# A change to a kernel

A Trainium2 kernel in Tile for eight cores. Each change is traced through the code before it is run; then its result is given, and at the end why.

## The reference

~~~python
import numpy as np
import jax
import jax.numpy as jnp
def _softmax(x, axis=-1):
    return jax.nn.softmax(x, axis=axis)
def _gelu(x):
    return jax.nn.gelu(x, approximate=True)
def _silu(x):
    return jax.nn.silu(x)
def _sigmoid(x):
    return jax.nn.sigmoid(x)
def _layernorm(x, axis=-1, eps=1e-05):
    m = jnp.mean(x, axis=axis, keepdims=True)
    v = jnp.var(x, axis=axis, keepdims=True)
    return (x - m) / jnp.sqrt(v + eps)
def _scatter_add(tgt, idx, src, axis=0):
    return tgt.at[idx].add(src)
def _segment_sum(src, seg, n):
    return jax.ops.segment_sum(src, seg, n)
kernel_name = 'mk_adj_ffn_d1_adj_r2_facdbe'
def setup_float32(seed: int=0):
    np.random.seed(seed)
    _w = jnp.asarray
    def _rec_inputs():
        import jax
        import jax.numpy as jnp
        _gk = jax.random.key(0)
        x = -8.776e-05 + 1 * jax.random.normal(jax.random.fold_in(_gk, 1), (10000, 128), jnp.float32)
        _a = jax.random.bernoulli(jax.random.fold_in(_gk, 2), 0.0004, (10000, 10000))
        _a = jnp.logical_or(_a, jnp.eye(10000, dtype=bool))
        _af = _a.astype(jnp.float32)
        _af = _af * jax.random.uniform(jax.random.fold_in(_gk, 3), (10000, 10000), jnp.float32, 0.05, 1)
        adj = _af
        return (x, adj)
    x, adj = _rec_inputs()
    def _L0_gnn_setup():
        import jax, jax.numpy as jnp
        import numpy as np
        N_USER = 10000
        N_ITEM = 10000
        HID = 128
        key = jax.random.key(0)
        k1, k2, k3, k4, k5, k6, k7 = jax.random.split(key, 7)
        scale = 1.0 / np.sqrt(HID)
        return {'user_feat': jax.random.normal(k1, (N_USER, HID), dtype=jnp.float32), 'item_feat': jax.random.normal(k2, (N_ITEM, HID), dtype=jnp.float32), 'adj': jax.random.uniform(k3, (N_USER, N_ITEM), dtype=jnp.float32), 'W_item': jax.random.uniform(k4, (HID, HID), dtype=jnp.float32, minval=-scale, maxval=scale), 'b_item': jax.random.uniform(k5, (HID,), dtype=jnp.float32, minval=-scale, maxval=scale), 'W_user': jax.random.uniform(k6, (HID, HID), dtype=jnp.float32, minval=-scale, maxval=scale), 'b_user': jax.random.uniform(k7, (HID,), dtype=jnp.float32, minval=-scale, maxval=scale)}
    _L0_gnn_all = _L0_gnn_setup()
    _L0_gnn_in = {k: v for k, v in _L0_gnn_all.items() if k in ('item_feat', 'W_item', 'b_item', 'W_user', 'b_user')}
    del _L0_gnn_all
    def _L0_ffn_setup():
        import jax, jax.numpy as jnp
        import numpy as np
        TOP_K = 2
        LN_EPS = 1e-05
        key = jax.random.key(0)
        ks = jax.random.split(key, 8)
        B, S, D, E, H = (16, 512, 128, 8, 512)
        x = jax.random.normal(ks[0], (B, S, D), dtype=jnp.float32)
        Wr = jax.random.normal(ks[1], (D, E), dtype=jnp.float32) * 0.1
        br = jnp.zeros((E,), dtype=jnp.float32)
        ln_g = jnp.ones((E, D), dtype=jnp.float32)
        ln_b = jnp.zeros((E, D), dtype=jnp.float32)
        W1 = jax.random.normal(ks[2], (E, D, H), dtype=jnp.float32) * (1.0 / np.sqrt(D))
        b1 = jnp.zeros((E, H), dtype=jnp.float32)
        W2 = jax.random.normal(ks[3], (E, H, D), dtype=jnp.float32) * (1.0 / np.sqrt(H))
        b2 = jnp.zeros((E, D), dtype=jnp.float32)
        return {'x': x, 'Wr': Wr, 'br': br, 'ln_g': ln_g, 'ln_b': ln_b, 'W1': W1, 'b1': b1, 'W2': W2, 'b2': b2}
    _L0_ffn_all = _L0_ffn_setup()
    _L0_ffn_in = {k: v for k, v in _L0_ffn_all.items() if k in ('Wr', 'br', 'ln_g', 'ln_b', 'W1', 'b1', 'W2', 'b2')}
    del _L0_ffn_all
    return {'x': x, 'adj': adj, 'L0_gnn_item_feat': _L0_gnn_in['item_feat'], 'L0_gnn_W_item': _L0_gnn_in['W_item'], 'L0_gnn_b_item': _L0_gnn_in['b_item'], 'L0_gnn_W_user': _L0_gnn_in['W_user'], 'L0_gnn_b_user': _L0_gnn_in['b_user'], 'L0_ffn_Wr': _L0_ffn_in['Wr'], 'L0_ffn_br': _L0_ffn_in['br'], 'L0_ffn_ln_g': _L0_ffn_in['ln_g'], 'L0_ffn_ln_b': _L0_ffn_in['ln_b'], 'L0_ffn_W1': _L0_ffn_in['W1'], 'L0_ffn_b1': _L0_ffn_in['b1'], 'L0_ffn_W2': _L0_ffn_in['W2'], 'L0_ffn_b2': _L0_ffn_in['b2']}
def reference_float32(x, adj, L0_gnn_item_feat, L0_gnn_W_item, L0_gnn_b_item, L0_gnn_W_user, L0_gnn_b_user, L0_ffn_Wr, L0_ffn_br, L0_ffn_ln_g, L0_ffn_ln_b, L0_ffn_W1, L0_ffn_b1, L0_ffn_W2, L0_ffn_b2):
    import jax
    import jax.numpy as jnp
    def _L0_gnn_ref(user_feat, item_feat, adj, W_item, b_item, W_user, b_user):
        import jax, jax.numpy as jnp
        import numpy as np
        N_USER = 10000
        N_ITEM = 10000
        HID = 128
        h = item_feat @ W_item.T + b_item
        b = user_feat @ W_user.T + b_user
        return jax.nn.relu(adj @ h + b)
    def _L0_ffn_ref(x, Wr, br, ln_g, ln_b, W1, b1, W2, b2):
        import jax, jax.numpy as jnp
        import numpy as np
        TOP_K = 2
        LN_EPS = 1e-05
        B, S, D = x.shape
        N = B * S
        xt = x.reshape(N, D)
        logits = xt @ Wr + br
        probs = jax.nn.softmax(logits, axis=-1)
        top_p, top_idx = jax.lax.top_k(probs, TOP_K)
        weights = top_p / top_p.sum(axis=-1, keepdims=True)
        mu = xt.mean(axis=-1, keepdims=True)
        var = ((xt - mu) ** 2).mean(axis=-1, keepdims=True)
        xn = (xt - mu) * jax.lax.rsqrt(var + LN_EPS)
        xe = xn[None, :, :] * ln_g[:, None, :] + ln_b[:, None, :]
        h = jax.nn.gelu(jnp.einsum('end,edh->enh', xe, W1) + b1[:, None, :], approximate=False)
        y = jnp.einsum('enh,ehd->end', h, W2) + b2[:, None, :]
        y_tok = jnp.transpose(y, (1, 0, 2))
        sel = jnp.take_along_axis(y_tok, top_idx[:, :, None], axis=1)
        out = (weights[:, :, None] * sel).sum(axis=1)
        return out.reshape(B, S, D)
    x = x + _L0_gnn_ref(_layernorm(x, axis=-1), L0_gnn_item_feat, adj, L0_gnn_W_item, L0_gnn_b_item, L0_gnn_W_user, L0_gnn_b_user)
    x = x + _L0_ffn_ref(_layernorm(x, axis=-1)[None], L0_ffn_Wr, L0_ffn_br, L0_ffn_ln_g, L0_ffn_ln_b, L0_ffn_W1, L0_ffn_b1, L0_ffn_W2, L0_ffn_b2)[0]
    return x
_drawn_inputs = setup_float32
def setup_float32(seed=0):
    import zlib
    import numpy as np
    out = dict(_drawn_inputs(seed))
    spreads = {'L0_ffn_br': (0.0, 0.1),
     'L0_ffn_ln_g': (1.0, 0.2),
     'L0_ffn_ln_b': (0.0, 0.1),
     'L0_ffn_b1': (0.0, 0.1),
     'L0_ffn_b2': (0.0, 0.1)}
    factors = {}
    for name, (base, spread) in spreads.items():
        noise = np.random.default_rng([zlib.crc32(name.encode()), seed]).standard_normal(out[name].shape)
        drawn = base * np.exp(spread * noise) if base else spread * noise
        out[name] = jnp.asarray(drawn.astype(out[name].dtype))
    for name, factor in factors.items():
        out[name] = (out[name] * factor).astype(out[name].dtype)
    return out
def setup_inputs():
    return {k: jnp.asarray(v).astype(jnp.bfloat16) for k, v in setup_float32(0).items()}
def reference(**inputs):
    out = reference_float32(**{k: v.astype(jnp.float32) for k, v in inputs.items()})
    return jax.tree.map(lambda v: v.astype(jnp.bfloat16), out)
~~~

## The kernel

This version passes the check below.

~~~python
import concourse.bass as bass
from concourse import mybir
from concourse.masks import make_identity
BF = mybir.dt.bfloat16
F32 = mybir.dt.float32
U32 = mybir.dt.uint32
ACTF = mybir.ActivationFunctionType
OP = mybir.AluOpType
ET = mybir.EngineType
ALL = ("core_a", "core_b", "hbm")
NR = 1250
NRAW = 3
NAT = 2
P = 125
NCH = 10
NB = 39
GW = NB * 64
REM = 4 * GW
D = 128
E = 8
H = 512
EPS = 1e-5
def input_shard_spec():
    return {"x": (ALL, None), "adj": (ALL, None)}
def kernel(tc, ins, outs):
    nc = tc.nc
    x, adj, item = ins["x"], ins["adj"], ins["L0_gnn_item_feat"]
    w_item, b_item = ins["L0_gnn_W_item"], ins["L0_gnn_b_item"]
    w_user, b_user = ins["L0_gnn_W_user"], ins["L0_gnn_b_user"]
    wr, br = ins["L0_ffn_Wr"], ins["L0_ffn_br"]
    ln_g, ln_b = ins["L0_ffn_ln_g"], ins["L0_ffn_ln_b"]
    w1, b1, w2, b2 = ins["L0_ffn_W1"], ins["L0_ffn_b1"], ins["L0_ffn_W2"], ins["L0_ffn_b2"]
    out = outs[0]
    adj_v = adj[:, :].rearrange("(p c) j -> p c j", c=NCH)
    with (
        tc.sbuf_pool(name="const", bufs=1) as cp,
        tc.sbuf_pool(name="work", bufs=3) as wp,
        tc.sbuf_pool(name="small", bufs=2) as sp,
        tc.psum_pool(name="zp", bufs=2) as zp,
        tc.psum_pool(name="hp", bufs=2) as hp,
        tc.psum_pool(name="yp", bufs=2) as yp,
        tc.psum_pool(name="mp", bufs=2) as mp,
        tc.manual_schedule(engines={ET.PE, ET.Activation, ET.DVE, ET.SP, ET.Pool}),
    ):
        raws = [cp.tile([128, 4, GW], BF, name=f"raw{i}") for i in range(NRAW)]
        ats = [cp.tile([128, NB, 128, 2], BF, name=f"at{i}") for i in range(NAT)]
        for i in range(NRAW):
            (nc.vector if i < 2 else nc.gpsimd).memset(raws[i][:, 3, :], 0.0)
        itm = cp.tile([128, NB, 258], BF, name="itm")
        nc.gpsimd.memset(itm[:, :, 0:1], 1.0)
        nc.gpsimd.memset(itm[:, :, 257:258], 1.0)
        ident = cp.tile([128, 128], BF, name="ident")
        make_identity(nc, ident[:])
        def load_item(b0, b1):
            for g in range(4):
                nc.sync.dma_start(
                    out=itm[32 * g : 32 * g + 32, b0:b1, 1:257],
                    in_=item[g * GW + 64 * b0 : g * GW + 64 * b1, :].rearrange("(b r q) d -> r b (q d)", r=32, q=2),
                )
        def load(c, b0=0, b1=NB):
            r = raws[c % NRAW]
            for g in range(4):
                s = adj_v[:, c, g * GW + 64 * b0 : g * GW + 64 * b1]
                nc.sync.dma_start(
                    out=r[32 * g : 32 * g + 32, 0:3, 64 * b0 : 64 * b1], in_=s[0:96].rearrange("(t u) j -> u t j", u=32)
                )
                nc.sync.dma_start(out=r[32 * g : 32 * g + 29, 3, 64 * b0 : 64 * b1], in_=s[96:125])
        def transp(c, t, b0=0, b1=NB):
            v = ats[c % NAT][:].bitcast(F32).rearrange("p b u o -> p b (u o)")
            nc.vector.transpose(
                v[:, b0:b1, 32 * t : 32 * t + 32], raws[c % NRAW][:, t, 64 * b0 : 64 * b1].bitcast(F32)
            )
        xs = cp.tile([P, NCH, D], BF, name="xs")
        nc.scalar.dma_start(out=xs[:], in_=x[:, :].rearrange("(p c) d -> p c d", c=NCH))
        wi_n = cp.tile([128, 128], BF, name="wi_n")
        nc.scalar.dma_start(out=wi_n[:], in_=w_item[:, :])
        wu_n = cp.tile([128, 128], BF, name="wu_n")
        nc.scalar.dma_start(out=wu_n[:], in_=w_user[:, :])
        arem = cp.tile([P, NCH, 16], BF, name="arem")
        nc.scalar.dma_start(out=arem[:], in_=adj_v[:, :, REM : REM + 16])
        itr = cp.tile([16, 130], BF, name="itr")
        nc.gpsimd.memset(itr[:, 0:1], 1.0)
        nc.gpsimd.memset(itr[:, 129:130], 0.0)
        nc.scalar.dma_start(out=itr[:, 1:129], in_=item[REM : REM + 16, :])
        bi_bc = cp.tile([128, D], BF, name="bi_bc")
        nc.scalar.dma_start(out=bi_bc[:], in_=b_item[:].partition_broadcast(128))
        bu_bc = cp.tile([128, D], BF, name="bu_bc")
        nc.scalar.dma_start(out=bu_bc[:], in_=b_user[:].partition_broadcast(128))
        br_bc = cp.tile([128, E], BF, name="br_bc")
        nc.scalar.dma_start(out=br_bc[:], in_=br[:].partition_broadcast(128))
        wr_s = cp.tile([128, E], BF, name="wr_s")
        nc.scalar.dma_start(out=wr_s[:], in_=wr[:, :])
        b2_s = cp.tile([E, D], BF, name="b2_s")
        nc.scalar.dma_start(out=b2_s[:], in_=b2[:, :])
        lng_n = cp.tile([E, D], BF, name="lng_n")
        nc.scalar.dma_start(out=lng_n[:], in_=ln_g[:, :])
        lnb_n = cp.tile([E, D], BF, name="lnb_n")
        nc.scalar.dma_start(out=lnb_n[:], in_=ln_b[:, :])
        b1_t = cp.tile([128, E, 4], BF, name="b1_t")
        nc.scalar.dma_start(out=b1_t[:], in_=b1[:, :].rearrange("e (p c) -> p e c", c=4))
        HB = 20
        load_item(0, HB)
        load(0, 0, HB)
        load_item(HB, NB)
        load(0, HB, NB)
        w1_s = cp.tile([128, E, H], BF, name="w1_s")
        nc.sync.dma_start(out=w1_s[:], in_=w1[:, :, :].rearrange("e d h -> d e h"))
        w2_s = cp.tile([128, E, 4, D], BF, name="w2_s")
        nc.sync.dma_start(out=w2_s[:], in_=w2[:, :, :].rearrange("e (p c) d -> p e c d", c=4))
        for c in range(1, NRAW):
            load(c)
        iota8 = cp.tile([128, E], F32, name="iota8")
        nc.gpsimd.iota(iota8[:], [[1, E]], base=0, channel_multiplier=0, allow_small_or_imprecise_dtypes=True)
        mhalf = cp.tile([128, NCH], F32, name="mhalf")
        nc.gpsimd.memset(mhalf[:], -0.5)
        def mtile(shape, dt):
            return mp.tile(shape, dt, name="m")
        wiT = cp.tile([128, 128], BF, name="wiT")
        wuT = cp.tile([128, 128], BF, name="wuT")
        lngT = cp.tile([128, E], F32, name="lngT")
        lnbT = cp.tile([128, E], BF, name="lnbT")
        for dst, src, k in ((wiT, wi_n, 128), (wuT, wu_n, 128), (lngT, lng_n, E), (lnbT, lnb_n, E)):
            ps = mtile([128, 128], BF)
            nc.tensor.transpose(ps[:, :k], src[:], ident[:k, :k])
            nc.scalar.copy(dst[:], ps[:, :k])
        aremT = cp.tile([16, NCH, 128], BF, name="aremT")
        for c0 in (0, 5):
            ps = mtile([16, 5, 128], BF)
            for c in range(5):
                nc.tensor.transpose(ps[:, c, :P], arem[:, c0 + c, :], ident[:P, :P])
            nc.scalar.copy(aremT[:, c0 : c0 + 5, :P], ps[:, :, :P])
        st0 = cp.tile([P, NCH, 6], F32, name="st0")
        mv0 = cp.tile([P, NCH, 2], F32, name="mv0")
        for c in range(NCH):
            nc.vector.bn_stats(st0[:, c, :], xs[:, c, :])
        for c in range(NCH):
            nc.vector.bn_aggr(mv0[:, c, :], st0[:, c, :])
        r0 = cp.tile([P, NCH], F32, name="r0")
        nc.gpsimd.tensor_scalar(out=r0[:], in0=mv0[:, :, 1], scalar1=EPS, scalar2=None, op0=OP.add)
        nc.gpsimd.tensor_tensor(out=r0[:], in0=r0[:], in1=mhalf[:P, :], op=OP.pow)
        for t in range(4):
            transp(0, t, 0, HB)
        ub = cp.tile([P, NCH, D], F32, name="ub")
        def user_part(c):
            xf = sp.tile([P, D], F32, name="xf")
            nc.gpsimd.tensor_scalar(
                out=xf[:], in0=xs[:, c, :], scalar1=mv0[:, c, 0:1], scalar2=r0[:, c : c + 1],
                op0=OP.subtract, op1=OP.mult,
            )
            hl = sp.tile([P, 2, D], BF, name="hl0")
            nc.gpsimd.tensor_copy(hl[:, 0, :], xf[:])
            nc.gpsimd.tensor_tensor(out=hl[:, 1, :], in0=xf[:], in1=hl[:, 0, :], op=OP.subtract)
            ps = mtile([128, 2, 128], BF)
            for i in range(2):
                nc.tensor.transpose(ps[:, i, :P], hl[:, i, :], ident[:P, :P])
            xT = sp.tile([128, 2, P], BF, name="xT0")
            nc.scalar.copy(xT[:], ps[:, :, :P])
            pu = mtile([P, D], F32)
            for i in range(2):
                nc.tensor.matmul(pu[:], xT[:, i, :], wuT[:], start=(i == 0), stop=(i == 1))
            nc.vector.tensor_tensor(out=ub[:, c, :], in0=pu[:], in1=bu_bc[:P, :], op=OP.add)
        w1p = cp.tile([128, E, 4, 128], BF, name="w1p")
        b1p = cp.tile([128, E * 4], F32, name="b1p")
        def prep_w1(e):
            wv = w1_s[:, e, :].rearrange("d (p c) -> d c p", c=4)
            nc.gpsimd.tensor_scalar(
                out=w1p[:, e, :, :], in0=wv, scalar1=lngT[:, e : e + 1], scalar2=None, op0=OP.mult
            )
        def prep_b1():
            pb = mtile([128, E * 4], F32)
            for e in range(E):
                wv = w1_s[:, e, :].rearrange("d (p c) -> d c p", c=4)
                for k in range(4):
                    nc.tensor.matmul(pb[:, 4 * e + k : 4 * e + k + 1], wv[:, k, :], lnbT[:, e : e + 1], start=True, stop=True)
            nc.vector.tensor_tensor(out=b1p[:], in0=pb[:], in1=b1_t[:].rearrange("p e c -> p (e c)"), op=OP.add)
        zs = [None] * NCH
        def agg_gen(c):
            z = zp.tile([P, 130], F32, name="z")
            zs[c] = z
            at = ats[c % NAT]
            nc.tensor.matmul(z[:, :], aremT[:, c, :P], itr[:], start=True, stop=False)
            for b in range(NB):
                nc.tensor.matmul(z[:, 0:129], at[:, b, 0:P, 0], itm[:, b, 0:129], start=False, stop=False)
                yield
                nc.tensor.matmul(z[:, 1:130], at[:, b, 0:P, 1], itm[:, b, 129:258], start=False, stop=(b == NB - 1))
                yield
        def take(g, n):
            if g is None:
                return
            for _ in range(n):
                if next(g, 0) == 0:
                    return
        outb = cp.tile([128, NCH, D], BF, name="outb")
        S = [dict() for _ in range(NCH)]
        def post0(c):
            s, z = S[c], zs[c]
            hl = s["hl"] = sp.tile([P, 2, D], BF, name="hl")
            nc.scalar.copy(hl[:, 0, :], z[:, 1:129])
            rs = sp.tile([P, 1], F32, name="rs")
            nc.vector.tensor_scalar(out=rs[:], in0=z[:, 0:1], scalar1=z[:, 129:130], scalar2=None, op0=OP.add)
            nc.vector.tensor_tensor(out=hl[:, 1, :], in0=z[:, 1:129], in1=hl[:, 0, :], op=OP.subtract)
            t0 = s["t0"] = sp.tile([P, D], F32, name="t0")
            nc.gpsimd.tensor_scalar(out=t0[:], in0=bi_bc[:P, :], scalar1=rs[:], scalar2=None, op0=OP.mult)
            nc.gpsimd.tensor_tensor(out=t0[:], in0=t0[:], in1=ub[:, c, :], op=OP.add)
        def post1(c):
            s = S[c]
            ps = mtile([128, 2, 128], BF)
            for i in range(2):
                nc.tensor.transpose(ps[:, i, :P], s["hl"][:, i, :], ident[:P, :P])
            zT = s["zT"] = sp.tile([128, 2, P], BF, name="zT")
            nc.scalar.copy(zT[:], ps[:, :, :P])
        def post2(c):
            s = S[c]
            pre = mtile([P, D], F32)
            for i in range(2):
                nc.tensor.matmul(pre[:], s["zT"][:, i, :], wiT[:], start=(i == 0), stop=(i == 1))
            t = sp.tile([P, D], F32, name="t")
            nc.vector.tensor_tensor(out=t[:], in0=pre[:], in1=s["t0"][:], op=OP.add)
            x1 = s["x1"] = sp.tile([P, D], F32, name="x1", bufs=3)
            nc.vector.scalar_tensor_tensor(out=x1[:], in0=t[:], scalar=0.0, in1=xs[:, c, :], op0=OP.max, op1=OP.add)
            st = sp.tile([P, 6], F32, name="st")
            nc.vector.bn_stats(st[:], x1[:])
            mv = sp.tile([P, 2], F32, name="mv")
            nc.vector.bn_aggr(mv[:], st[:])
            q = sp.tile([P, 2], F32, name="q")
            nc.gpsimd.tensor_scalar(out=q[:, 0:1], in0=mv[:, 1:2], scalar1=EPS, scalar2=None, op0=OP.add)
            nc.gpsimd.tensor_scalar(out=q[:, 1:2], in0=mv[:, 1:2], scalar1=1.0 + EPS, scalar2=EPS * EPS, op0=OP.mult, op1=OP.add)
            r = sp.tile([P, 2], F32, name="r")
            nc.gpsimd.tensor_tensor(out=r[:], in0=q[:], in1=mhalf[:P, 0:2], op=OP.pow)
            xf = sp.tile([P, D], F32, name="xf1")
            nc.vector.tensor_scalar(
                out=xf[:], in0=x1[:], scalar1=mv[:, 0:1], scalar2=r[:, 1:2], op0=OP.subtract, op1=OP.mult
            )
            ir = s["ir"] = sp.tile([P, 1], F32, name="ir")
            nc.gpsimd.tensor_scalar(out=ir[:], in0=q[:, 1:2], scalar1=r[:, 1:2], scalar2=r[:, 0:1], op0=OP.mult, op1=OP.mult)
            xh = s["xh"] = sp.tile([P, 2, D], BF, name="xh")
            nc.scalar.copy(xh[:, 0, :], xf[:])
            nc.gpsimd.tensor_tensor(out=xh[:, 1, :], in0=xf[:], in1=xh[:, 0, :], op=OP.subtract)
        def post3(c):
            s = S[c]
            ps = mtile([128, 2, 128], BF)
            for i in range(2):
                nc.tensor.transpose(ps[:, i, :P], s["xh"][:, i, :], ident[:P, :P])
            xT = s["xT"] = sp.tile([128, 2, P], BF, name="xT")
            nc.scalar.copy(xT[:], ps[:, :, :P])
        def post4(c):
            s = S[c]
            lg = mtile([P, E], F32)
            for i in range(2):
                nc.tensor.matmul(lg[:], s["xT"][:, i, :], wr_s[:], start=(i == 0), stop=(i == 1))
            l = sp.tile([P, E], F32, name="l")
            nc.vector.scalar_tensor_tensor(out=l[:], in0=lg[:], scalar=s["ir"][:], in1=br_bc[:P, :], op0=OP.mult, op1=OP.add)
            m8 = sp.tile([P, E], F32, name="m8")
            i8 = sp.tile([P, E], U32, name="i8")
            nc.vector.max(m8[:], l[:])
            nc.vector.max_index(i8[:], m8[:], l[:])
            dd = sp.tile([P, 1], F32, name="dd")
            nc.gpsimd.tensor_tensor(out=dd[:], in0=m8[:, 0:1], in1=m8[:, 1:2], op=OP.subtract)
            th = sp.tile([P, 1], F32, name="th")
            nc.scalar.activation(th[:], dd[:], ACTF.Tanh, scale=0.5)
            idf = sp.tile([P, 2], F32, name="idf")
            nc.gpsimd.tensor_copy(idf[:], i8[:, 0:2])
            wa = sp.tile([P, 2], F32, name="wa")
            nc.gpsimd.tensor_scalar(out=wa[:, 0:1], in0=th[:], scalar1=0.5, scalar2=0.5, op0=OP.mult, op1=OP.add)
            nc.gpsimd.tensor_scalar(out=wa[:, 1:2], in0=th[:], scalar1=-0.5, scalar2=0.5, op0=OP.mult, op1=OP.add)
            o = sp.tile([P, 2, E], F32, name="o")
            for i in range(2):
                nc.gpsimd.tensor_scalar(
                    out=o[:, i, :], in0=iota8[:P, :], scalar1=idf[:, i : i + 1], scalar2=wa[:, i : i + 1], op0=OP.is_equal, op1=OP.mult
                )
            w = s["w"] = sp.tile([P, E], F32, name="w", bufs=3)
            nc.gpsimd.tensor_tensor(out=w[:], in0=o[:, 0, :], in1=o[:, 1, :], op=OP.add)
            wb = s["wb"] = sp.tile([P, E], BF, name="wb")
            nc.gpsimd.tensor_copy(wb[:], w[:])
        def post5(c):
            s = S[c]
            ps = mtile([E, 128], BF)
            nc.tensor.transpose(ps[:, :P], s["wb"][:], ident[:P, :P])
            wT = s["wT"] = sp.tile([E, P], BF, name="wT")
            nc.scalar.copy(wT[:], ps[:, :P])
        def post6(c):
            s = S[c]
            pb2 = mtile([P, D], F32)
            nc.tensor.matmul(pb2[:], s["wT"][:], b2_s[:], start=True, stop=True)
            acc = s["acc"] = sp.tile([P, D], F32, name="acc", bufs=3)
            nc.vector.tensor_tensor(out=acc[:], in0=pb2[:], in1=s["x1"][:], op=OP.add)
        def mm1(c, e):
            s = S[c]
            h = hp.tile([128, 4, P], F32, name="h")
            hT = s["hT", e] = wp.tile([128, 4, P], BF, name="hT")
            for k in range(4):
                nc.tensor.matmul(h[:, k, :], w1p[:, e, k, :], s["xT"][:, 0, :], start=True, stop=True)
            if c >= NCH - 2 and e % 2 == 0:
                hb = wp.tile([128, 4, P], F32, name="hb", bufs=2)
                nc.vector.tensor_tensor(
                    out=hb[:], in0=h[:], in1=b1p[:, 4 * e : 4 * e + 4].unsqueeze(2).broadcast_to([128, 4, P]), op=OP.add
                )
                nc.scalar.activation(hT[:], hb[:], ACTF.Gelu)
            else:
                for k in range(4):
                    nc.scalar.activation(hT[:, k, :], h[:, k, :], ACTF.Gelu, bias=b1p[:, 4 * e + k : 4 * e + k + 1])
        def mm2(c, e):
            s = S[c]
            y = yp.tile([P, D], F32, name="y")
            for k in range(4):
                nc.tensor.matmul(y[:], s["hT", e][:, k, :], w2_s[:, e, k, :], start=(k == 0), stop=(k == 3))
            dst = outb[:P, c, :] if e == E - 1 else s["acc"][:]
            nc.vector.scalar_tensor_tensor(
                out=dst, in0=y[:], scalar=s["w"][:, e : e + 1], in1=s["acc"][:], op0=OP.mult, op1=OP.add
            )
        user_part(0)
        g0 = agg_gen(0)
        take(g0, 2 * HB)
        for t in range(4):
            transp(0, t, HB, NB)
        load(NRAW)
        for c in range(1, 4):
            user_part(c)
        take(g0, 99)
        post0(0)
        for t in range(4):
            transp(1, t)
        load(NRAW + 1)
        post1(0)
        post2(0)
        post3(0)
        post4(0)
        prep_b1()
        for e in range(E):
            prep_w1(e)
        g1 = agg_gen(1)
        take(g1, 99)
        post5(0)
        post6(0)
        for c in range(4, NCH):
            user_part(c)
        for t in range(4):
            transp(2, t)
        load(NRAW + 2)
        for c in range(NCH):
            g = agg_gen(c + 2) if c + 2 < NCH else None
            n = c + 1 if c + 1 < NCH else None
            tr = c + 3 if c + 3 < NCH else None
            for e in range(E + 1):
                if e < E:
                    mm1(c, e)
                if n is not None and e == 0:
                    post0(n)
                take(g, 9)
                if e >= 1:
                    mm2(c, e - 1)
                if n is not None and e in (1, 2, 4, 5, 7, 8):
                    {1: post1, 2: post2, 4: post3, 5: post4, 7: post5, 8: post6}[e](n)
                if tr is not None and e in (1, 3, 5, 7):
                    transp(tr, e // 2)
                    if e == 7 and tr + NRAW < NCH:
                        load(tr + NRAW)
                take(g, 9)
            take(g, 99)
        every = cp.tile([128, 8, NCH, D], BF, name="every")
        with tc.collective(replica_groups=[list(range(8))], shared_outs=[every[:]], sems=1) as cc:
            (recv,) = cc.sems
            inc = cc.remote_dma_broadcast_einops(every[:P], outb[:P], remote_sem=recv, repeat="R p c d -> S p R c d")
            cc.wait_inc(recv, inc, acquire=[every[:]])
        nc.sync.dma_start(out=out[:, :].rearrange("(r p c) d -> p r c d", r=8, c=NCH), in_=every[:P])
~~~

## The check

Each version is built for the chip and then run in the instruction-level simulator with its race detector on. The run must end, and the outputs must be finite and agree with the reference within bounds. A version can fail by a data race, a semaphore race, a deadlock, NaN or inf, wrong values, a read of memory that it has not written, or a refusal by the build. The simulator fills memory that was never written with NaN and refuses most reads of bytes that still belong to an earlier tile. Tile gives a tile its slot at its first write; tiles of one tag take their slots in the order in which the code first writes them, while other ready work may be reordered; a deadlock over slots is found when the kernel is built.

## Change 1, to the kernel above

~~~diff
--- before.py
+++ after.py
@@ -37,12 +37,13 @@
         tc.sbuf_pool(name="work", bufs=3) as wp,
         tc.sbuf_pool(name="small", bufs=2) as sp,
         tc.psum_pool(name="zp", bufs=2) as zp,
-        tc.psum_pool(name="hp", bufs=2) as hp,
+        tc.psum_pool(name="hp", bufs=3) as hp,
         tc.psum_pool(name="yp", bufs=2) as yp,
-        tc.psum_pool(name="mp", bufs=2) as mp,
+        tc.psum_pool(name="mp", bufs=1) as mp,
         tc.manual_schedule(engines={ET.PE, ET.Activation, ET.DVE, ET.SP, ET.Pool}),
     ):
-        raws = [cp.tile([128, 4, GW], BF, name=f"raw{i}") for i in range(NRAW)]
+        flats = [cp.tile([128, 10240], BF, name=f"raw{i}") for i in range(NRAW)]
+        raws = [f[:, 0 : 4 * GW].rearrange("p (t j) -> p t j", t=4) for f in flats]
         ats = [cp.tile([128, NB, 128, 2], BF, name=f"at{i}") for i in range(NAT)]
         for i in range(NRAW):
             (nc.vector if i < 2 else nc.gpsimd).memset(raws[i][:, 3, :], 0.0)
@@ -143,19 +144,19 @@
         ub = cp.tile([P, NCH, D], F32, name="ub")
         def user_part(c):
             xf = sp.tile([P, D], F32, name="xf")
-            nc.gpsimd.tensor_scalar(
+            nc.vector.tensor_scalar(
                 out=xf[:], in0=xs[:, c, :], scalar1=mv0[:, c, 0:1], scalar2=r0[:, c : c + 1],
                 op0=OP.subtract, op1=OP.mult,
             )
             hl = sp.tile([P, 2, D], BF, name="hl0")
-            nc.gpsimd.tensor_copy(hl[:, 0, :], xf[:])
+            nc.scalar.copy(hl[:, 0, :], xf[:])
             nc.gpsimd.tensor_tensor(out=hl[:, 1, :], in0=xf[:], in1=hl[:, 0, :], op=OP.subtract)
             ps = mtile([128, 2, 128], BF)
             for i in range(2):
                 nc.tensor.transpose(ps[:, i, :P], hl[:, i, :], ident[:P, :P])
             xT = sp.tile([128, 2, P], BF, name="xT0")
             nc.scalar.copy(xT[:], ps[:, :, :P])
-            pu = mtile([P, D], F32)
+            pu = yp.tile([P, D], F32, name="y")
             for i in range(2):
                 nc.tensor.matmul(pu[:], xT[:, i, :], wuT[:], start=(i == 0), stop=(i == 1))
             nc.vector.tensor_tensor(out=ub[:, c, :], in0=pu[:], in1=bu_bc[:P, :], op=OP.add)
@@ -163,9 +164,13 @@
         b1p = cp.tile([128, E * 4], F32, name="b1p")
         def prep_w1(e):
             wv = w1_s[:, e, :].rearrange("d (p c) -> d c p", c=4)
-            nc.gpsimd.tensor_scalar(
-                out=w1p[:, e, :, :], in0=wv, scalar1=lngT[:, e : e + 1], scalar2=None, op0=OP.mult
-            )
+            dst, g = w1p[:, e, :, :], lngT[:, e : e + 1]
+            if e in (2, 6):
+                nc.gpsimd.tensor_scalar(out=dst, in0=wv, scalar1=g, scalar2=None, op0=OP.mult)
+            elif e % 2 == 0:
+                nc.vector.tensor_scalar(out=dst, in0=wv, scalar1=g, scalar2=None, op0=OP.mult)
+            else:
+                nc.scalar.activation(dst, wv, ACTF.Copy, scale=g)
         def prep_b1():
             pb = mtile([128, E * 4], F32)
             for e in range(E):
@@ -192,24 +197,26 @@
                     return
         outb = cp.tile([128, NCH, D], BF, name="outb")
         S = [dict() for _ in range(NCH)]
-        def post0(c):
+        def s0(c):
             s, z = S[c], zs[c]
+            zf = sp.tile([P, 130], F32, name="zf")
             hl = s["hl"] = sp.tile([P, 2, D], BF, name="hl")
+            nc.scalar.copy(zf[:], z[:, :])
             nc.scalar.copy(hl[:, 0, :], z[:, 1:129])
+            nc.gpsimd.tensor_tensor(out=hl[:, 1, :], in0=zf[:, 1:129], in1=hl[:, 0, :], op=OP.subtract)
             rs = sp.tile([P, 1], F32, name="rs")
-            nc.vector.tensor_scalar(out=rs[:], in0=z[:, 0:1], scalar1=z[:, 129:130], scalar2=None, op0=OP.add)
-            nc.vector.tensor_tensor(out=hl[:, 1, :], in0=z[:, 1:129], in1=hl[:, 0, :], op=OP.subtract)
+            nc.gpsimd.tensor_tensor(out=rs[:], in0=zf[:, 0:1], in1=zf[:, 129:130], op=OP.add)
             t0 = s["t0"] = sp.tile([P, D], F32, name="t0")
             nc.gpsimd.tensor_scalar(out=t0[:], in0=bi_bc[:P, :], scalar1=rs[:], scalar2=None, op0=OP.mult)
             nc.gpsimd.tensor_tensor(out=t0[:], in0=t0[:], in1=ub[:, c, :], op=OP.add)
-        def post1(c):
+        def s1(c):
             s = S[c]
             ps = mtile([128, 2, 128], BF)
             for i in range(2):
                 nc.tensor.transpose(ps[:, i, :P], s["hl"][:, i, :], ident[:P, :P])
             zT = s["zT"] = sp.tile([128, 2, P], BF, name="zT")
             nc.scalar.copy(zT[:], ps[:, :, :P])
-        def post2(c):
+        def s2(c):
             s = S[c]
             pre = mtile([P, D], F32)
             for i in range(2):
@@ -220,30 +227,33 @@
             nc.vector.scalar_tensor_tensor(out=x1[:], in0=t[:], scalar=0.0, in1=xs[:, c, :], op0=OP.max, op1=OP.add)
             st = sp.tile([P, 6], F32, name="st")
             nc.vector.bn_stats(st[:], x1[:])
-            mv = sp.tile([P, 2], F32, name="mv")
+            mv = s["mv"] = sp.tile([P, 2], F32, name="mv")
             nc.vector.bn_aggr(mv[:], st[:])
             q = sp.tile([P, 2], F32, name="q")
             nc.gpsimd.tensor_scalar(out=q[:, 0:1], in0=mv[:, 1:2], scalar1=EPS, scalar2=None, op0=OP.add)
             nc.gpsimd.tensor_scalar(out=q[:, 1:2], in0=mv[:, 1:2], scalar1=1.0 + EPS, scalar2=EPS * EPS, op0=OP.mult, op1=OP.add)
-            r = sp.tile([P, 2], F32, name="r")
+            r = s["r"] = sp.tile([P, 2], F32, name="r")
             nc.gpsimd.tensor_tensor(out=r[:], in0=q[:], in1=mhalf[:P, 0:2], op=OP.pow)
-            xf = sp.tile([P, D], F32, name="xf1")
-            nc.vector.tensor_scalar(
-                out=xf[:], in0=x1[:], scalar1=mv[:, 0:1], scalar2=r[:, 1:2], op0=OP.subtract, op1=OP.mult
-            )
+            nb = s["nb"] = sp.tile([P, 1], F32, name="nb")
+            nc.gpsimd.tensor_scalar(out=nb[:], in0=mv[:, 0:1], scalar1=r[:, 1:2], scalar2=-1.0, op0=OP.mult, op1=OP.mult)
             ir = s["ir"] = sp.tile([P, 1], F32, name="ir")
             nc.gpsimd.tensor_scalar(out=ir[:], in0=q[:, 1:2], scalar1=r[:, 1:2], scalar2=r[:, 0:1], op0=OP.mult, op1=OP.mult)
+            xf = s["xf"] = sp.tile([P, D], F32, name="xf1")
+            nc.gpsimd.tensor_scalar(
+                out=xf[:], in0=x1[:], scalar1=r[:, 1:2], scalar2=nb[:], op0=OP.mult, op1=OP.add
+            )
+        def s3(c):
+            s = S[c]
             xh = s["xh"] = sp.tile([P, 2, D], BF, name="xh")
-            nc.scalar.copy(xh[:, 0, :], xf[:])
-            nc.gpsimd.tensor_tensor(out=xh[:, 1, :], in0=xf[:], in1=xh[:, 0, :], op=OP.subtract)
-        def post3(c):
+            nc.scalar.activation(xh[:, 0, :], s["x1"][:], ACTF.Identity, bias=s["nb"][:], scale=s["r"][:, 1:2])
+            nc.gpsimd.tensor_tensor(out=xh[:, 1, :], in0=s["xf"][:], in1=xh[:, 0, :], op=OP.subtract)
+        def s4(c):
             s = S[c]
             ps = mtile([128, 2, 128], BF)
             for i in range(2):
                 nc.tensor.transpose(ps[:, i, :P], s["xh"][:, i, :], ident[:P, :P])
-            xT = s["xT"] = sp.tile([128, 2, P], BF, name="xT")
-            nc.scalar.copy(xT[:], ps[:, :, :P])
-        def post4(c):
+            nc.scalar.copy(s["xT"][:], ps[:, :, :P])
+        def s5(c):
             s = S[c]
             lg = mtile([P, E], F32)
             for i in range(2):
@@ -251,15 +261,17 @@
             l = sp.tile([P, E], F32, name="l")
             nc.vector.scalar_tensor_tensor(out=l[:], in0=lg[:], scalar=s["ir"][:], in1=br_bc[:P, :], op0=OP.mult, op1=OP.add)
             m8 = sp.tile([P, E], F32, name="m8")
-            i8 = sp.tile([P, E], U32, name="i8")
+            i8 = s["i8"] = sp.tile([P, E], U32, name="i8")
             nc.vector.max(m8[:], l[:])
             nc.vector.max_index(i8[:], m8[:], l[:])
-            dd = sp.tile([P, 1], F32, name="dd")
+            dd = s["dd"] = sp.tile([P, 1], F32, name="dd")
             nc.gpsimd.tensor_tensor(out=dd[:], in0=m8[:, 0:1], in1=m8[:, 1:2], op=OP.subtract)
+        def s6(c):
+            s = S[c]
             th = sp.tile([P, 1], F32, name="th")
-            nc.scalar.activation(th[:], dd[:], ACTF.Tanh, scale=0.5)
+            nc.scalar.activation(th[:], s["dd"][:], ACTF.Tanh, scale=0.5)
             idf = sp.tile([P, 2], F32, name="idf")
-            nc.gpsimd.tensor_copy(idf[:], i8[:, 0:2])
+            nc.gpsimd.tensor_copy(idf[:], s["i8"][:, 0:2])
             wa = sp.tile([P, 2], F32, name="wa")
             nc.gpsimd.tensor_scalar(out=wa[:, 0:1], in0=th[:], scalar1=0.5, scalar2=0.5, op0=OP.mult, op1=OP.add)
             nc.gpsimd.tensor_scalar(out=wa[:, 1:2], in0=th[:], scalar1=-0.5, scalar2=0.5, op0=OP.mult, op1=OP.add)
@@ -272,94 +284,168 @@
             nc.gpsimd.tensor_tensor(out=w[:], in0=o[:, 0, :], in1=o[:, 1, :], op=OP.add)
             wb = s["wb"] = sp.tile([P, E], BF, name="wb")
             nc.gpsimd.tensor_copy(wb[:], w[:])
-        def post5(c):
+        def s7(c):
             s = S[c]
             ps = mtile([E, 128], BF)
             nc.tensor.transpose(ps[:, :P], s["wb"][:], ident[:P, :P])
             wT = s["wT"] = sp.tile([E, P], BF, name="wT")
             nc.scalar.copy(wT[:], ps[:, :P])
-        def post6(c):
+        def s8(c):
             s = S[c]
             pb2 = mtile([P, D], F32)
             nc.tensor.matmul(pb2[:], s["wT"][:], b2_s[:], start=True, stop=True)
+            pbs = sp.tile([P, D], F32, name="pbs")
+            nc.scalar.copy(pbs[:], pb2[:])
             acc = s["acc"] = sp.tile([P, D], F32, name="acc", bufs=3)
-            nc.vector.tensor_tensor(out=acc[:], in0=pb2[:], in1=s["x1"][:], op=OP.add)
-        def mm1(c, e):
-            s = S[c]
-            h = hp.tile([128, 4, P], F32, name="h")
-            hT = s["hT", e] = wp.tile([128, 4, P], BF, name="hT")
-            for k in range(4):
-                nc.tensor.matmul(h[:, k, :], w1p[:, e, k, :], s["xT"][:, 0, :], start=True, stop=True)
-            if c >= NCH - 2 and e % 2 == 0:
-                hb = wp.tile([128, 4, P], F32, name="hb", bufs=2)
-                nc.vector.tensor_tensor(
-                    out=hb[:], in0=h[:], in1=b1p[:, 4 * e : 4 * e + 4].unsqueeze(2).broadcast_to([128, 4, P]), op=OP.add
+            nc.gpsimd.tensor_tensor(out=acc[:], in0=pbs[:], in1=s["x1"][:], op=OP.add)
+        def alloc_xT(cs):
+            n = len(cs)
+            t = sp.tile([128, 2, n, P], BF, name="xT", bufs=3)
+            for i, c in enumerate(cs):
+                S[c]["xT"], S[c]["xTg"] = t[:, :, i, :], t
+        def mm1(cs, e):
+            n = len(cs)
+            s = S[cs[0]]
+            hT = s["hT", e] = wp.tile([128, 4, n, P], BF, name="hT", bufs=4)
+            nk = 4 // n
+            for k0 in range(0, 4, nk):
+                h = hp.tile([128, nk, n * P], F32, name="h")
+                for k in range(nk):
+                    nc.tensor.matmul(h[:, k, :], w1p[:, e, k0 + k, :], s["xTg"][:, 0].rearrange("d n p -> d (n p)"), start=True, stop=True)
+                hv = hT[:, k0 : k0 + nk].rearrange("q k n p -> q k (n p)")
+                b = b1p[:, 4 * e + k0 : 4 * e + k0 + nk]
+                if cs[0] == NCH - 1 and e % 2 == 0:
+                    hb = wp.tile([128, nk, n * P], F32, name="hb", bufs=2)
+                    nc.vector.tensor_tensor(out=hb[:], in0=h[:], in1=b.unsqueeze(2).broadcast_to([128, nk, n * P]), op=OP.add)
+                    nc.scalar.activation(hv, hb[:], ACTF.Gelu)
+                else:
+                    for k in range(nk):
+                        nc.scalar.activation(hv[:, k, :], h[:, k, :], ACTF.Gelu, bias=b[:, k : k + 1])
+        def mm2(cs, e):
+            n = len(cs)
+            s = S[cs[0]]
+            y = yp.tile([P, n, D], F32, name="y")
+            for i in range(n):
+                for k in range(4):
+                    nc.tensor.matmul(y[:, i, :], s["hT", e][:, k, i, :], w2_s[:, e, k, :], start=(k == 0), stop=(k == 3))
+            for i, c in enumerate(cs):
+                acc = S[c]["acc"]
+                nc.vector.scalar_tensor_tensor(
+                    out=outb[:P, c, :] if e == E - 1 else acc[:], in0=y[:, i, :], scalar=S[c]["w"][:, e : e + 1], in1=acc[:],
+                    op0=OP.mult, op1=OP.add,
                 )
-                nc.scalar.activation(hT[:], hb[:], ACTF.Gelu)
-            else:
-                for k in range(4):
-                    nc.scalar.activation(hT[:, k, :], h[:, k, :], ACTF.Gelu, bias=b1p[:, 4 * e + k : 4 * e + k + 1])
-        def mm2(c, e):
-            s = S[c]
-            y = yp.tile([P, D], F32, name="y")
-            for k in range(4):
-                nc.tensor.matmul(y[:], s["hT", e][:, k, :], w2_s[:, e, k, :], start=(k == 0), stop=(k == 3))
-            dst = outb[:P, c, :] if e == E - 1 else s["acc"][:]
-            nc.vector.scalar_tensor_tensor(
-                out=dst, in0=y[:], scalar=s["w"][:, e : e + 1], in1=s["acc"][:], op0=OP.mult, op1=OP.add
-            )
+        def tr(c, t):
+            if c < NCH:
+                transp(c, t)
+                if t == 3 and c + NRAW < NCH:
+                    load(c + NRAW)
+        def step(cs, aggs, per_slot, sched, trs, lag=2):
+            gens = [agg_gen(a) for a in aggs]
+            def agg(n):
+                while n > 0 and gens:
+                    if next(gens[0], 1) is None:
+                        n -= 1
+                    else:
+                        gens.pop(0)
+            trs = list(trs)
+            for e in range(E + lag):
+                for f, c in sched.get((e, "a"), ()):
+                    f(c)
+                if e < E:
+                    mm1(cs, e)
+                for f, c in sched.get((e, "b"), ()):
+                    f(c)
+                agg(per_slot // 2)
+                for f, c in sched.get((e, "c"), ()):
+                    f(c)
+                if e >= lag:
+                    mm2(cs, e - lag)
+                for _ in range(2 if e < 2 and len(cs) == 1 else 1):
+                    if trs:
+                        tr(*trs.pop(0))
+                agg(per_slot - per_slot // 2)
+                for f, c in sched.get((e, "d"), ()):
+                    f(c)
+            for t in trs:
+                tr(*t)
+            agg(999)
+        def run(g, n=999):
+            while n > 0:
+                if next(g, 1) is not None:
+                    return
+                n -= 1
         user_part(0)
+        user_part(1)
         g0 = agg_gen(0)
-        take(g0, 2 * HB)
+        run(g0, 2 * HB)
         for t in range(4):
             transp(0, t, HB, NB)
         load(NRAW)
-        for c in range(1, 4):
+        for c in range(2, 4):
             user_part(c)
-        take(g0, 99)
-        post0(0)
-        for t in range(4):
-            transp(1, t)
-        load(NRAW + 1)
-        post1(0)
-        post2(0)
-        post3(0)
-        post4(0)
+        run(g0)
+        alloc_xT([0])
+        s0(0)
+        s1(0)
+        s2(0)
+        s3(0)
+        s4(0)
         prep_b1()
         for e in range(E):
             prep_w1(e)
-        g1 = agg_gen(1)
-        take(g1, 99)
-        post5(0)
-        post6(0)
+        s5(0)
+        s6(0)
+        s7(0)
+        s8(0)
         for c in range(4, NCH):
             user_part(c)
         for t in range(4):
-            transp(2, t)
-        load(NRAW + 2)
-        for c in range(NCH):
-            g = agg_gen(c + 2) if c + 2 < NCH else None
-            n = c + 1 if c + 1 < NCH else None
-            tr = c + 3 if c + 3 < NCH else None
-            for e in range(E + 1):
-                if e < E:
-                    mm1(c, e)
-                if n is not None and e == 0:
-                    post0(n)
-                take(g, 9)
-                if e >= 1:
-                    mm2(c, e - 1)
-                if n is not None and e in (1, 2, 4, 5, 7, 8):
-                    {1: post1, 2: post2, 4: post3, 5: post4, 7: post5, 8: post6}[e](n)
-                if tr is not None and e in (1, 3, 5, 7):
-                    transp(tr, e // 2)
-                    if e == 7 and tr + NRAW < NCH:
-                        load(tr + NRAW)
-                take(g, 9)
-            take(g, 99)
-        every = cp.tile([128, 8, NCH, D], BF, name="every")
-        with tc.collective(replica_groups=[list(range(8))], shared_outs=[every[:]], sems=1) as cc:
+            tr(1, t)
+        step([0], [1], 10, {}, [(2, t) for t in range(4)], lag=1)
+        alloc_xT([1, 2])
+        g2 = agg_gen(2)
+        s0(1)
+        run(g2, 15)
+        s1(1)
+        run(g2, 15)
+        s2(1)
+        for t in range(4):
+            tr(3, t)
+        run(g2, 15)
+        s3(1)
+        run(g2, 15)
+        s4(1)
+        run(g2)
+        s5(1)
+        s0(2)
+        s1(2)
+        s6(1)
+        s2(2)
+        s3(2)
+        s7(1)
+        s8(1)
+        s4(2)
+        carry = 2
+        for j in range(4):
+            cs = [2 * j + 1, 2 * j + 2]
+            A, B = 2 * j + 3, 2 * j + 4
+            aggs = [c for c in (A, B) if c < NCH]
+            sched = {(0, "b"): [(s5, carry)], (1, "b"): [(s6, carry)], (1, "d"): [(s7, carry)], (2, "a"): [(s8, carry)]}
+            def add(key, f, c):
+                sched.setdefault(key, []).append((f, c))
+            alloc_xT(aggs)
+            for key, f in (((3, "b"), s0), ((3, "d"), s1), ((4, "d"), s2), ((5, "c"), s3), ((6, "a"), s4), ((6, "c"), s5), ((7, "b"), s6), ((7, "d"), s7), ((8, "b"), s8)):
+                add(key, f, A)
+            if B < NCH:
+                for key, f in (((6, "b"), s0), ((6, "d"), s1), ((7, "c"), s2), ((8, "c"), s3), ((9, "d"), s4)):
+                    add(key, f, B)
+            carry = B
+            trs = [(c, t) for c in (2 * j + 4, 2 * j + 5) for t in range(4)]
+            step(cs, aggs, 28, sched, trs)
+        step([9], [], 0, {}, [], lag=1)
+        every = flats[0][:].rearrange("p (r c d) -> p r c d", r=8, c=NCH)
+        with tc.collective(replica_groups=[list(range(8))], shared_outs=[every], sems=1) as cc:
             (recv,) = cc.sems
-            inc = cc.remote_dma_broadcast_einops(every[:P], outb[:P], remote_sem=recv, repeat="R p c d -> S p R c d")
-            cc.wait_inc(recv, inc, acquire=[every[:]])
-        nc.sync.dma_start(out=out[:, :].rearrange("(r p c) d -> p r c d", r=8, c=NCH), in_=every[:P])
+            inc = cc.remote_dma_broadcast_einops(every[0:P], outb[:P], remote_sem=recv, repeat="R p c d -> S p R c d")
+            cc.wait_inc(recv, inc, acquire=[every])
+        nc.sync.dma_start(out=out[:, :].rearrange("(r p c) d -> p r c d", r=8, c=NCH), in_=every[0:P])
~~~

### Trace

1. The hunks in order.
   - Pools: `hp` goes 2→3 and `mp` 2→1. Raw buffers become flat `[128, 10240]` tiles viewed as `raws`.
   - `user_part`: subtract/scale moves to Vector, the hi copy to Scalar, and `pu` to tag `y`.
   - `prep_w1`: split over Pool, Vector and Scalar.
   - `post0..6` become `s0..s8`, with new tiles `zf`, `nb`, `pbs`.
   - `alloc_xT`, `mm1`, `mm2` work on pairs of chunks.
   - `step`, `tr`, `run` replace the main loop and `take`. `lag=2` and `per_slot=28` are new.
   - `every` becomes a view of `flats[0]`.

2. PSUM. Is it still eight banks? zp 2 + hp 3 + yp 2 + mp 1 = 8. For pairs, `h` is `[128, 2, 250]` F32, 2000 B. For singles it is `[128, 4, 125]`, also 2000 B. `y` is 2·128·4 = 1024 B. Each fits a 2 KiB bank.

3. Accumulation in `y`. Groups i=0 and i=1 share a bank, and the Trainium skill's PSUM page says a first matmul clears has_written over the whole bank. Group 0 has run k=0..3 before group 1 starts, and nothing later adds to group 0, so its data stands.

4. SBUF. Raws and `every` took 59904 + 20480 = 80384 B and now take 61440 B. hT goes from 3000 to 8000 B, xT from 1000 to 3000 B, and zf and pbs add about 2 KiB. The total falls.

5. Slot cycles with `mp` at one buffer. Every `mtile` is written and evacuated inside its own function or loop body, so a later tile waits only for earlier instructions. Longer-lived tags: `w` has 3 slots. w(3) is first written in slot (7,"b") of the first pair step and takes w(0)'s slot, whose last read was in `step([0], ...)`. w(4) comes at (1,"b") of the next step, after [1,2] has ended. `acc` follows the same pattern with `s8` at (8,"b") and (2,"a"). `x1` has at most two live tiles. `hT` has 4 buffers against a lag of 2. `xT` has 3 against two live pairs. No backward wait appears.

6. Operand legality. `s0` copies `z` to `zf` on Scalar, then Pool reads only `zf`. `s8` likewise goes through `pbs`. No Pool operand lies in PSUM. `nb = -mean*r`, and `xf = x1*r + nb` equals the former `(x1-mean)*r`. `xh` hi uses the same affine on Scalar, and the low part is computed from `xf` minus that hi.

7. Is `z` complete when `s0` reads it? `agg_gen` yields 78 times (39 blocks × 2). With 28 per slot, 84 have been taken by the end of e=2, so `s0(A)` at (3,"b") sees a finished A. By the end of e=5, 168 ≥ 156, so `s0(B)` at (6,"b") sees a finished B. The final yield follows the stopping matmul.

8. Are the `ats` buffers filled before aggregation reads them? Early part: `tr(1, t)` for all t precedes `step([0], [1], ...)`. `tr(2, t)` runs inside that step, into `ats[0]`, after aggregation 0 is over. `agg_gen(2)` starts after the step, and `tr(3, t)` fills `ats[1]` after aggregation 1. All of these are in the proper order.

9. First pair step, j=0: cs=[1,2], A=3, B=4, trs=(4,0..3),(5,0..3). Since `len(cs) == 2`, `for _ in range(2 if e < 2 and len(cs) == 1 else 1)` pops one entry per e. Slot order is: 14 matmuls, `mm2`, one `tr`, 14 matmuls.
   - e=0: 14 taken; tr(4,0); 28.
   - e=1: 42; tr(4,1); 56.
   - e=2: 70; tr(4,2); then 14 more. Eight finish chunk 3 at 78, the generator is popped, and chunk 4's generator gives 6.
   - e=3: 14 more from chunk 4 (20 in total); only then tr(4,3).

10. What do those 20 matmuls read? `at[:, b, 0:P, 0]` and `at[:, b, 0:P, 1]` for b=0..9, with P=125, so columns 96..124 are included. `transp` with t=3 writes `v[:, b0:b1, 32 * t : 32 * t + 32]`, columns 96..127. At that point `ats[4 % 2] = ats[0]` holds columns 0..95 of chunk 4, but columns 96..127 still come from chunk 2, written by `tr(2, 3)`.

11. Could scheduling or tracking put tr(4,3) first? PE and DVE are both in `manual_schedule`, and dependencies follow the traced order. The matmul reads are traced first, so the later transpose is a write that waits for them. The access is therefore ordered, which excludes a race, and the bytes were written in the same tile, which excludes an unwritten read. The values are simply those of the wrong chunk.

12. Do other trips repeat it? j=1 has A=5, B=6 and tr(6,0..3) at e=0..3: same counts, stale chunk 4 columns. j=2 has B=8: same. j=3 has B=10, which `aggs` drops, so only A=9 runs, and tr(9,·) was done at e=4..7 of j=2. Affected: 29 rows × 125-row chunks 4, 6 and 8, or 87 of 1250 rows per core.

13. Size of the error. Ten of 39 blocks cover about a quarter of the items. With density 0.0004, 2560 items hold about one nonzero per row, so typically one true term is lost and one foreign term gained, besides some diagonals. Entries average about 0.5 and item projections are of order 0.5, while the output is of order 1. The added error also passes through layernorm, top-2 routing and the experts. That is far above bfloat16 rounding on several percent of the rows.

14. `every` over `flats[0]`. Size 8·10·128 = 10240 elements fits exactly. Could a peer write it while this core still transposes chunk 9 from raw0? tr(9,3) is traced long before the collective, and `shared_outs=[every]` names those bytes. How the collective holds peers back is not printed, so this stays a small residual risk.

15. Weighing: the stale `ats` columns are met on every schedule and give finite, wrong sums for chunks 4, 6 and 8. The residual risks are the collective over a reused buffer and the unknown tolerance. The forecast is wrong values.

Verdict before the run: it gives wrong values (chance of passing: 4 in 100).

### Result

The version gave wrong values.

~~~text
AssertionError: relative error 8.145718e-02 > 2e-2
assert 0.08145718255886569 < 0.02
~~~

## Trying a fix

Steps 9, 10 and 12 find it: chunks 4, 6 and 8 are aggregated partly before their last transpose, a likely source of 8.145718e-02 against 2e-2. One extra pop at e=0 suffices; two at e=1 as well would overwrite chunk A's buffer before its last eight matmuls.

~~~diff
--- before.py
+++ after.py
@@ -361,5 +361,5 @@
                 if e >= lag:
                     mm2(cs, e - lag)
-                for _ in range(2 if e < 2 and len(cs) == 1 else 1):
+                for _ in range(2 if e < 3 - len(cs) else 1):
                     if trs:
                         tr(*trs.pop(0))
~~~

In a pair step tr(B,0) and tr(B,1) run at e=0, tr(B,2) at e=1 and tr(B,3) at e=2 after 70 matmuls, before B's first at 78. The next chunk's transposes now start at e=3, after A's 78 matmuls, so `ats` is free. Single steps keep two pops for e below 2, and no slot count changes. The collective over `flats[0]` and a second numerical fault remain the risks. Chance of passing: 91 in 100.

The patched version passed the check.

The run confirms that one extra transpose at `e == 0` in a pair step suffices; the patched version was not run on a chip. It cures the fault: every transpose of B is now issued before B's first matmul. The pair aggregation, `lag=2` and the counts of 28 stay, and no part of the change is given up. The other steps call `tr` at places that need no mending.

## Why change 1 failed

The deciding rule is that Tile keeps a read before a write that is traced later, so a matmul traced before its chunk's transpose reads what the buffer's previous chunk left there, with no race and no unwritten byte. Before the change, `tr = c + 3` transposed a chunk in the iteration before the one that aggregated it. A chip running the failing order would compute the same wrong sums (not run).

The trace in hindsight. The forecast was right, and by the real cause. Steps 9, 10 and 12 decided it, and their counts hold, as do the byte sums of step 4.

Step 11 rested partly on how `manual_schedule` keeps the traced order; the wrong values fit it. Step 13's size was an estimate, and the run settles that the error exceeds the bound. Step 14's doubt about `every` over `flats[0]` concerns lines that the patched version keeps, so the check accepts that reuse; how the collective holds peers back remains unprinted.

To carry over. When producer and consumer of a double-buffered tile are re-interleaved by per-slot quotas, run both counters by hand: each write must be issued before the first read of the bytes that it writes, and after the last read of what those bytes held before.
